# A change to a kernel

A Trainium2 kernel in raw Bass. Each change is traced through the code before it is run; then its result is given, and at the end why.

## The inputs

From the reference program:

~~~python
kernel_name = 'mk_gnn_resnorm_d4_gnn_r32_ba1c04'
~~~

The reference program's inputs, by name, type and shape:

~~~text
x: float32 [3125, 16]
src: int32 [103125]
dst: int32 [103125]
edge_attr_16: float32 [103125, 16]
edge_attr_4: float32 [103125, 4]
edge_type_8: int32 [103125]
edge_type_90: int32 [103125]
edge_weight1: float32 [103125, 1]
node_vec1: float32 [3125, 1]
L0_gnn_eps1: float32 []
L0_gnn_w1a: float32 [16, 16]
L0_gnn_b1a: float32 [16]
L0_gnn_w1b: float32 [16, 16]
L0_gnn_b1b: float32 [16]
L0_gnn_eps2: float32 []
L0_gnn_w2a: float32 [16, 16]
L0_gnn_b2a: float32 [16]
L0_gnn_w2b: float32 [16, 16]
L0_gnn_b2b: float32 [16]
L1_gnn_emb_w: float32 [16, 128]
L1_gnn_emb_b: float32 [128]
L1_gnn_edge_w1: float32 [4, 260, 128]
L1_gnn_edge_b1: float32 [4, 128]
L1_gnn_edge_w2: float32 [4, 128, 128]
L1_gnn_edge_b2: float32 [4, 128]
L1_gnn_node_w1: float32 [4, 256, 128]
L1_gnn_node_b1: float32 [4, 128]
L1_gnn_node_w2: float32 [4, 128, 128]
L1_gnn_node_b2: float32 [4, 128]
L1_gnn_out_w: float32 [128, 16]
L1_gnn_out_b: float32 [16]
L2_gnn_Ws: float32 [16, 16]
L2_gnn_Wa: float32 [1, 48]
L2_gnn_weight: float32 [30, 16, 16]
L2_gnn_w_comp: float32 [90, 30]
L3_gnn_W1: float32 [8, 16, 32]
L3_gnn_root1: float32 [16, 32]
L3_gnn_b1: float32 [32]
L3_gnn_W2: float32 [8, 32, 16]
L3_gnn_root2: float32 [32, 16]
L3_gnn_b2: float32 [16]
~~~

## The kernel

This version passes the check below. Parts that the changes do not touch are left out, as marked.

~~~python
from contextlib import ExitStack
import concourse.bass as bass
# ... lines 3 to 8 stand in the diff
AX = mybir.AxisListType
P = 128
N, FIN = 3125, 16
E = 103125
NB = -(-N // P)
NP = NB * P
G = 4
GE = G * P
NG = E // GE + NB
U = 4
NG = -(-NG // U) * U
K = NG // U
NT = NG * G
# ... lines 22 to 24 left out
W = 8
HID, L = 128, 4
NREL, NBAS, NTYPE = 90, 30, 8
# ... lines 28 to 33 stand in the diff
            return (st or ctx).enter_context(nc.sbuf_tensor(name, shape, dt))
        def dram(name, shape, dt=F32):
            return nc.dram_tensor(name, shape, dt, kind="Internal").ap()
        def sem(name):
            return ctx.enter_context(nc.semaphore(name))
        class Chain:
            def __init__(self, name):
                self.sem, self.n = sem(name), 0
            def __call__(self, eng, ins, by=1):
                self.n += by
                ins.then_inc(self.sem, by)
                eng.wait_ge(self.sem, self.n)
        class Signal:
            def __init__(self, name):
                self.sem, self.n = sem(name), 0
            def base(self, adds):
                at = self.n
                self.n += adds
                return at
        v_chain, a_chain, p_chain = Chain("v_chain"), Chain("a_chain"), Chain("p_chain")
        sp_dma, pool_dma, act_dma = Chain("sp_dma"), Chain("pool_dma"), Chain("act_dma")
        to_pe, from_pe = Signal("vector_to_pe"), Signal("pe_to_vector")
        to_act, from_act = Signal("vector_to_act"), Signal("act_to_vector")
        gate_passed = sem("gate_passed")
# ... lines 58 to 63 stand in the diff
        agg_d = {w: dram(f"agg_by_dst_{w}", [NG * P, w]) for w in (16, 32, 136, 256)}
        p_tab = dram("p_tab", [NP, HID])
        q_tab = dram("q_tab", [NP, HID])
        x_tab = dram("x_tab", [NP, FIN])
        h_tab = dram("h_tab", [NP, FIN])
# ... lines 69 to 71 left out
        ident = sb("ident", [P, P])
        iota_row = sb("iota_row", [P, P])
        iota_p = sb("iota_p", [P, 1])
# ... lines 75 to 77 left out
        tmp = sb("tmp", [P, NB, FIN])
# ... lines 79 to 88 left out
        src_d = sb("src_d", [P, NT], I32)
        rel_d = sb("rel_d", [P, NT], I32)
        loc_d = sb("loc_d", [P, NT])
        typ_d = sb("typ_d", [P, NT])
        hea_d = sb("hea_d", [P, NT])
        keep_d = sb("keep_d", [P, NG])
        last_d = sb("last_d", [P, NB], I32)
        nrm_d = sb("nrm_d", [P, NB, NTYPE])
# ... lines 97 to 102 stand in the diff
            for p0, p1 in ((0, full16), (full16, FULL)):
                v = src[p0 * T:p1 * T]
                v = v.rearrange("(p t) -> p t", t=T) if len(src.shape) == 1 else v.rearrange("(p t) k -> p t k", t=T)
                pairs.append((dst[p0:p1], v[:, lo:hi]))
            n = min(hi, TAIL) - lo
            if n > 0:
                v = src[FULL * T + lo:FULL * T + lo + n]
                v = v.rearrange("(p t) -> p t", p=1) if len(src.shape) == 1 else v.rearrange("(p t) k -> p t k", p=1)
                pairs.append((dst[FULL:FULL + 1, 0:n], v))
            return pairs
        with ExitStack() as st:
            ws = sb("ws", [FIN, FIN], F32, st)
# ... lines 115 to 120 stand in the diff
                @block.gpsimd
                def _(pool):
                    p_chain(pool, pool.memset(ident[:, :], 0.0))
                    p_chain(pool, pool.affine_select(out=ident[:, :], in_=ident[:, :], compare_op=ALU.not_equal,
# ... lines 125 to 130 left out
                def _(sp):
                    sp.wait_ge(s_init, 1)
                    with nc.allow_non_contiguous_dma(reason="small weights"):
                        sp_dma(sp, sp.dma_start(ws[:, :], a["L2_gnn_Ws"]), 16)
                        sp_dma(sp, sp.dma_start(wa[:, :], a["L2_gnn_Wa"].rearrange("a (k o) -> o (a k)", k=3)), 16)
                        full = (N // P) * P
                        sp_dma(sp, sp.dma_start(x[:, 0:N // P, :], a["x"][0:full, :].rearrange("(b p) f -> p b f", p=P)), 16)
                        sp_dma(sp, sp.dma_start(x[0:N - full, NB - 1, :], a["x"][full:N, :]), 16)
                        nv = a["node_vec1"].rearrange("n a -> (n a)")
# ... lines 140 to 151 stand in the diff
                    v_chain(dve, dve.tensor_scalar(wab[:, 0, :], ones16[:, :], wa[:, 1:2], None, ALU.mult))
                    dve.tensor_scalar(wab[:, 1, :], ones16[:, :], wa[:, 2:3], None, ALU.mult).then_inc(to_pe.sem, 1)
                    dve.wait_ge(from_pe.sem, b_fpe + 1)
                    v_chain(dve, dve.tensor_copy(a_rows[:, :, :], banks[0][:, 0:32].rearrange("p (k i) -> p k i", k=2)))
                    v_chain(dve, dve.tensor_copy(a_cols[:, :], banks[1][0:FIN, 0:3]))
                @block.tensor
                def _(pe):
                    pe.wait_ge(to_pe.sem, b_pe + 1)
                    pe.matmul(banks[0][:, 0:16], wab[:, 0, :], ws[:, :], start=True, stop=True)
                    pe.matmul(banks[0][:, 16:32], wab[:, 1, :], ws[:, :], start=True, stop=True)
                    pe.matmul(banks[1][0:FIN, 0:3], ws[:, :], wa[:, :], start=True, stop=True).then_inc(from_pe.sem, 1)
        with ExitStack() as st:
# ... lines 164 to 181 left out
            with ExitStack() as st2:
# ... lines 183 to 194 left out
                with nc.Block() as block:
                    @block.gpsimd
                    def _(pool):
# ... lines 198 to 202 left out
                        pool.iota(iota_g[:, :], [[1, NG]], base=0, channel_multiplier=0, **kw).then_inc(s_const, 1)
                    @block.sync
                    def _(sp):
                        sp.wait_ge(s_pad, 1)
                        with nc.allow_non_contiguous_dma(reason="records"):
# ... lines 208 to 211 left out
                            for lst in (list_s, list_d):
                                view = lst[0:P * NT, :].rearrange("(p t) w -> p t w", p=P)
                                for c in range(8):
                                    sp.dma_start(view[:, c * (NT // 8):(c + 1) * (NT // 8), :], padt[:, :, :]).then_inc(s_t8, 16)
# ... lines 216 to 222 left out
                    def _(pe):
                        pe.wait_ge(s_const, 1)
                        for k in range(2):
                            pe.wait_ge(s_cnt, k + 1)
                            pe.matmul(banks[0][:, 0:NB], tri[:, :], cnt[:, :], start=True, stop=True)
                            pe.matmul(banks[1][:, 0:NB], ones[:, :], cnt[:, :], start=True, stop=True).then_inc(s_tri, 1)
# ... lines 229 to 309 left out
            for k, (rec, lst) in enumerate(((rec_s, list_s), (rec_d, list_d))):
                with nc.Block() as block:
                    @block.vector
                    def _(dve):
                        def fill(i, h, wait):
# ... lines 315 to 317 left out
                            dve.tensor_copy(rpos[:, h, :], pos_i[k][:, bass.ds(i * 8 + h * 4, 4)]).then_inc(ring_ready, 1)
# ... lines 319 to 331 left out
                                                            ring[:, h, j, :], None).then_inc(scattered[h], 16)
                        for h in range(2):
                            pool.wait_ge(scattered[h], (k + 1) * (T // 8) * 64)
# ... lines 335 to 340 stand in the diff
                @block.sync
                def _(sp):
                    sp.dma_start(lt[:, :, :].rearrange("p t w -> p (t w)"),
                                 list_s[0:P * NT, :].rearrange("(p t) w -> p (t w)", p=P)).then_inc(s_l, 16)
                    sp.wait_ge(s_take, 1)
                    sp.wait_ge(s_tr, 10)
                    sp.dma_start(lt[:, :, :].rearrange("p t w -> p (t w)"),
                                 list_d[0:P * NT, :].rearrange("(p t) w -> p (t w)", p=P)).then_inc(s_l, 16)
# ... lines 349 to 354 stand in the diff
                    for r in range(5):
                        w = (0, 3, 4, 5, 6)[r]
                        for hf in range(2):
                            n = 2 * r + hf
                            if n >= 2:
                                pe.wait_ge(s_cp, n - 1)
                            for c in range(4):
# ... lines 362 to 367 stand in the diff
                    dve.tensor_copy(loc_s[:, :], lt[:, :, 0])
                    dve.tensor_copy(col_s[:, 0:NT], lt[:, :, 1].bitcast(I32))
                    dve.tensor_copy(w_s[:, :], lt[:, :, 2]).then_inc(s_take, 1)
                    for n in range(10):
                        dve.wait_ge(s_tr, n + 1)
                        dve.tensor_copy(rowbuf[0:C8, n // 2, 4 * (n % 2):4 * (n % 2) + 4, :],
                                        banks[n % 2][0:C8, :].rearrange("t (c p) -> t c p", c=4)).then_inc(s_cp, 1)
                    dve.wait_ge(s_l, 32)
                    dve.tensor_copy(loc_d[:, :], lt[:, :, 0])
                    dve.tensor_copy(src_d[:, 0:NT], lt[:, :, 1].bitcast(I32))
# ... lines 378 to 383 stand in the diff
        def there(k, h, lag=0):
            return not isinstance(k, int) or lag <= k * U + h < NG
        def turns(eng, step):
            for k in (0, 1):
                for h in range(U):
                    step(k, h)
            with eng.Fori(2, K - 1) as k:
                for h in range(U):
                    step(k, h)
            for h in range(U):
                step(K - 1, h)
# ... lines 395 to 411 stand in the diff
                oh = sb(f"oh{turn}", [P, U, G, P], F32, st)
                rhs = got if mode == "plain" else sb(f"rhs{turn}", [P, U, G, width], F32, st)
# ... lines 414 to 427 stand in the diff
                                                        IndirectOffsetOnAxis(ap=idx[:, h, j:j + 1], axis=0)).then_inc(d_got[h], 16)
                        turns(pool, gather)
                        for h in range(U):
                            pool.wait_ge(d_stored[h], 16 * (k0 + K))
# ... lines 432 to 437 left out
                    def _(sp):
                        def save_sum(k, h):
                            sp.wait_ge(d_acc, g0 + k * U + h + 1)
                            sp.dma_start(store[bass.ds((k * U + h) * P, P), :], acc[:, h, :]).then_inc(d_stored[h], 16)
# ... lines 442 to 466 stand in the diff
                                dve.wait_ge(d_sum, g0 + n - U + 1)
                            ins = dve.tensor_tensor(oh[:, h, :, :], iota_row[:, None, :].to_broadcast([P, G, P]),
                                                    loc_d[:, bass.ds(n * G, G)][:, :, None].to_broadcast([P, G, P]), ALU.is_equal)
                            if mode == "plain":
                                ins.then_inc(d_rhs, 1)
                                return
                            if typed:
                                dve.tensor_tensor(oh8[:, h, :, :], iota8[:, None, :].to_broadcast([P, G, NTYPE]),
                                                  typ_d[:, bass.ds(n * G, G)][:, :, None].to_broadcast([P, G, NTYPE]),
                                                  ALU.is_equal).then_inc(d_part, 1)
# ... lines 477 to 483 stand in the diff
                                        got[:, h, j, None, :].to_broadcast([P, NTYPE, f]),
# ... lines 485 to 491 stand in the diff
                            dve.tensor_tensor(rhs[:, h, :, 0:16], got[:, h, :, 0:16],
                                              gate[:, h, :, None].to_broadcast([P, G, 16]), ALU.mult).then_inc(d_rhs, 1)
                        def add(k, h):
                            n = k * U + h
                            dve.wait_ge(d_sum, g0 + n + 1)
                            if there(k, h, U):
                                dve.wait_ge(d_stored[h], 16 * (k0 + k))
# ... lines 499 to 516 stand in the diff
                @block.tensor
                def _(pe):
                    for c, (at, n) in enumerate(CH):
                        if c >= 2:
                            pe.wait_ge(to_pe.sem, b_cp + c - 1)
                        for j in range(n // P):
                            m = pe.transpose(banks[c % 2][0:f, j * P:(j + 1) * P], src[:, at // P + j, :], ident[:, :])
                        m.then_inc(from_pe.sem, 1)
                @block.vector
                def _(dve):
                    for c, (at, n) in enumerate(CH):
                        dve.wait_ge(from_pe.sem, b_tr + c + 1)
                        dve.tensor_copy(dst[0:f, at:at + n], banks[c % 2][0:f, 0:n]).then_inc(to_pe.sem, 1)
        def features(ws_, ins_, dst, m_, func, bias, add_to=None, mask=None):
            b_mm, b_ev = from_pe.base(len(CH)), from_act.base(len(CH))
            with nc.Block() as block:
                @block.tensor
                def _(pe):
                    for c, (at, n) in enumerate(CH):
                        if c >= 2:
                            pe.wait_ge(from_act.sem, b_ev + c - 1)
                        for q, (w_, i_) in enumerate(zip(ws_, ins_)):
                            m = pe.matmul(banks[c % 2][0:m_, 0:n], w_, i_[:, at:at + n], start=(q == 0), stop=(q == len(ws_) - 1))
                        m.then_inc(from_pe.sem, 1)
                @block.scalar
                def _(act):
                    for c, (at, n) in enumerate(CH):
                        act.wait_ge(from_pe.sem, b_mm + c + 1)
                        act.activation(dst[0:m_, at:at + n], banks[c % 2][0:m_, 0:n], func, bias=bias).then_inc(from_act.sem, 1)
# ... lines 546 to 556 left out
                def _(pe):
                    for b in range(NB):
                        for q, (i_, w_) in enumerate(pairs):
                            pe.matmul(banks[bank][:, b * m_:(b + 1) * m_], i_[:, b * P:(b + 1) * P], w_,
                                      start=(q == 0), stop=(q == len(pairs) - 1))
# ... lines 562 to 565 left out
        def layernorm(dve, b_act):
# ... lines 567 to 572 left out
            dve.tensor_scalar(var, var, 1.0 / FIN, EPS, ALU.mult, ALU.add).then_inc(to_act.sem, 1)
# ... lines 574 to 579 left out
        def load(pairs):
            with nc.Block() as block:
                @block.sync
                def _(sp):
                    with nc.allow_non_contiguous_dma(reason="small weights"):
                        for d, s_ in pairs:
                            sp.dma_start(d, s_).then_inc(sp_dma.sem, 16)
                            sp_dma.n += 16
                    sp.wait_ge(sp_dma.sem, sp_dma.n)
# ... lines 589 to 594 left out
        with ExitStack() as st:
# ... lines 596 to 601 left out
            agg = sb("agg0", [P, NB, FIN], F32, st)
            hT = sb("hT", [FIN, NP], F32, st)
            h1T = sb("h1T", [FIN, NP], F32, st)
            load([(w1a[:, :], a["L0_gnn_w1a"]), (w1b[:, :], a["L0_gnn_w1b"]), (w2a[:, :], a["L0_gnn_w2a"]),
                  (w2b[:, :], a["L0_gnn_w2b"]), (b1a[:, :], column(a["L0_gnn_b1a"])), (b2a[:, :], column(a["L0_gnn_b2a"])),
                  (b1b[:, :], spread(a["L0_gnn_b1b"], 16)), (b2b[:, :], spread(a["L0_gnn_b2b"], 16)),
# ... lines 608 to 614 stand in the diff
                        if layer == 0:
                            v_chain(dve, dve.tensor_scalar(eps[:, :], eps[:, :], 1.0, None, ALU.add))
                        v_chain(dve, dve.scalar_tensor_tensor(agg[:, :, :], h_in[:, :, :], eps[:, layer:layer + 1],
                                                              agg[:, :, :], ALU.mult, ALU.add))
# ... lines 619 to 625 left out
                        def _(dve):
                            v_chain(dve, dve.tensor_tensor(h[:, :, :], out0, row(bb_), ALU.add))
                            v_chain(dve, dve.tensor_scalar(h[:, :, :], h[:, :, :], 0.0, None, ALU.max))
# ... lines 629 to 631 left out
                with nc.Block() as block:
                    @block.vector
                    def _(dve):
# ... lines 635 to 637 left out
                        dve.tensor_tensor(h[:, :, :], h[:, :, :], each(mx), ALU.subtract).then_inc(to_act.sem, 1)
                        dve.wait_ge(from_act.sem, b_fr + 1)
                        dve.tensor_reduce(sm, tmp[:, :, :], AX.X, ALU.add).then_inc(to_act.sem, 1)
# ... lines 641 to 645 left out
                    def _(act):
                        act.wait_ge(to_act.sem, b_to + 1)
                        act.activation(tmp[:, :, :], h[:, :, :], ACT.Exp).then_inc(from_act.sem, 1)
                        act.wait_ge(to_act.sem, b_to + 2)
                        act.activation(stat[:, 2, :], stat[:, 1, :], ACT.Ln).then_inc(from_act.sem, 1)
                        root_step(act, b_to + 2)
        m_idx, m_oht, m_ohm, m_z1, m_h1, m_z2, m_z2b, m_h2, m_sum, m_acc = (
            sem("m_" + n) for n in ("idx", "oht", "ohm", "z1", "h1", "z2", "z2b", "h2", "sum", "acc"))
        m_got, m_ld, m_stored = ([sem(f"m_{n}{h}") for h in range(U)] for n in ("got", "ld", "stored"))
        def edge_mlp(layer, we, w2, b1, b2, agg):
            g0, k0 = layer * NG, layer * K
            with ExitStack() as st:
# ... lines 658 to 660 left out
                places = sb(f"places{layer}", [P, U, GE], F32, st)
# ... lines 662 to 668 left out
                with nc.Block() as block:
                    @block.gpsimd
                    def _(pool):
                        def gather(k, h):
                            n = k * U + h
                            if there(k, h, U):
                                pool.wait_ge(m_z1, g0 + n - U + 1)
                            pool.wait_ge(m_idx, g0 + n + 1)
# ... lines 677 to 681 left out
                        for h in range(U):
                            pool.wait_ge(m_stored[h], 16 * (k0 + K))
# ... lines 684 to 689 left out
                    def _(sp):
                        def fetch(k, h):
                            n = k * U + h
                            if there(k, h, U):
                                sp.wait_ge(m_z1, g0 + n - U + 1)
                                sp.wait_ge(m_oht, g0 + n - U + 1)
                            sp.dma_start(places[:, h, :], rows_s[0:1, bass.ds(n * GE, GE)].to_broadcast([P, GE])).then_inc(m_ld[h], 16)
                            sp.dma_start(eat[:, h, :], rows_s[1:5, bass.ds(n * GE, GE)]).then_inc(m_ld[h], 16)
                            row = sp.value_load(blk_s[0:1, bass.ds(n, 1)], min_val=0, max_val=NP - P)
                            sp.dma_start(pb[:, h, :], p_tab[bass.ds(row, P), :]).then_inc(m_ld[h], 16)
                        turns(sp, fetch)
                    @block.tensor
                    def _(pe):
                        def first(k, h):
                            n = k * U + h
                            if there(k, h, 2):
                                pe.wait_ge(m_h1, g0 + n - 1)
                            pe.wait_ge(m_ld[h], 48 * (k0 + k + 1))
                            pe.wait_ge(m_oht, g0 + n + 1)
# ... lines 709 to 711 left out
                            pe.wait_ge(m_got[h], 16 * G * (k0 + k + 1))
# ... lines 713 to 715 left out
                        def second(k, h):
                            n = k * U + h
                            if there(k, h, 2):
                                pe.wait_ge(m_z2b, g0 + n - 1)
                            pe.wait_ge(m_h1, g0 + n + 1)
# ... lines 721 to 723 left out
                        def sums(k, h):
                            n = k * U + h
                            if there(k, h, 2):
                                pe.wait_ge(m_acc, g0 + n - 1)
                            pe.wait_ge(m_ohm, g0 + n + 1)
                            pe.wait_ge(m_h2, g0 + n + 1)
# ... lines 730 to 732 left out
                        def step(k, h):
                            first(k, h)
                            if there(k, h, 1):
                                second(*moved(k, h, -1))
                            if there(k, h, 2):
                                sums(*moved(k, h, -2))
# ... lines 739 to 743 left out
                    def _(act):
                        def one(k, h):
                            n = k * U + h
                            if there(k, h, 2):
                                act.wait_ge(m_z2, g0 + n - 1)
                            act.wait_ge(m_z1, g0 + n + 1)
                            act.activation(h1[:, h % 2, :], banks[h % 2][:, 0:GE], ACT.Silu, bias=b1).then_inc(m_h1, 1)
                        def two(k, h):
                            n = k * U + h
                            if there(k, h, 2):
                                act.wait_ge(m_sum, g0 + n - 1)
                            act.wait_ge(m_z2b, g0 + n + 1)
                            act.activation(h2[:, h % 2, :, :], z2b[:, h % 2, :, :], ACT.Silu).then_inc(m_h2, 1)
                        def save_sum(k, h):
                            act.wait_ge(m_acc, g0 + k * U + h + 1)
                            act.dma_start(agg_s[bass.ds((k * U + h) * P, P), :], acc[:, h, :]).then_inc(m_stored[h], 16)
                        def step(k, h):
                            one(k, h)
                            if there(k, h, 1):
                                two(*moved(k, h, -1))
                            if there(k, h, 3):
                                save_sum(*moved(k, h, -3))
# ... lines 766 to 770 left out
                    def _(dve):
                        def indices(k, h):
                            if not there(k, h):
                                return
                            if there(k, h, U):
                                dve.wait_ge(m_got[h], 16 * G * (k0 + k))
                            dve.tensor_copy(qidx[:, h, :], col_s[:, bass.ds((k * U + h) * G, G)]).then_inc(m_idx, 1)
                        def build(k, h):
                            if not there(k, h):
                                return
                            if there(k, h, U):
                                dve.wait_ge(m_z1, g0 + k * U + h - U + 1)
# ... lines 783 to 809 left out
                        def step(k, h):
# ... lines 811 to 826 left out
        with ExitStack() as st:
# ... lines 828 to 831 left out
            agg = sb("agg1", [P, NB, HID], F32, st)
# ... lines 833 to 846 left out
                def _(dve):
                    v_chain(dve, dve.memset(maskT[:, :], 0.0))
# ... lines 849 to 853 left out
            for layer in range(L):
# ... lines 855 to 863 left out
                with nc.Block() as block:
                    @block.tensor
                    def _(pe):
                        for b in range(NB):
                            if b >= 2:
                                pe.wait_ge(to_pe.sem, b_cp + b - 1)
                            pe.matmul(banks[b % 2][:, 0:2 * HID], hT[:, b * P:(b + 1) * P],
                                      wpq[:, :, :].rearrange("p k f -> p (k f)"), start=True, stop=True).then_inc(from_pe.sem, 1)
                    @block.vector
                    def _(dve):
                        for b in range(NB):
# ... lines 875 to 877 left out
                            dve.tensor_copy(pq[:, b % 2, :, :], banks[b % 2][:, 0:2 * HID].rearrange("p (k f) -> p k f", k=2)).then_inc(to_pe.sem, 1)
# ... lines 879 to 895 left out
                def _(dve):
                    o = banks[0][:, 0:NB * FIN].rearrange("p (b f) -> p b f", b=NB)
                    v_chain(dve, dve.tensor_tensor(tmp[:, :, :], o, row(bout), ALU.add))
                    v_chain(dve, dve.tensor_tensor(tmp[:, :, :], tmp[:, :, :], each(nodev), ALU.mult))
                    v_chain(dve, dve.tensor_tensor(x[:, :, :], x[:, :, :], tmp[:, :, :], ALU.add))
                    layernorm(dve, b_fr)
                @block.scalar
                def _(act):
                    root_step(act, b_to)
        with ExitStack() as st:
# ... lines 906 to 911 left out
            agg = sb("agg2", [P, NB, 32], F32, st)
# ... lines 913 to 918 left out
                def _(pe):
                    pe.matmul(banks[0][0:NREL, 0:256], wcT[:, :], vv[:, :, :].rearrange("b i o -> b (i o)"), start=True, stop=True)
            with nc.Block() as block:
                @block.vector
                def _(dve):
                    v_chain(dve, dve.tensor_copy(gg[:, :, :], banks[0][0:NREL, 0:256].rearrange("r (i o) -> r i o", i=16)))
# ... lines 925 to 930 left out
                def _(dve):
                    v_chain(dve, dve.tensor_copy(wr[:, :, 0:16], wl[:, :, :]))
                    v_chain(dve, dve.tensor_copy(wr[:, :, 16:17], a_cols[:, None, 0:1].to_broadcast([FIN, NREL, 1])))
                    v_chain(dve, dve.tensor_tensor(tmp[:, :, :], x[:, :, :], a_rows[:, 1:2, :].to_broadcast([P, NB, FIN]), ALU.mult))
                    v_chain(dve, dve.tensor_reduce(s3[:, :], tmp[:, :, :], AX.X, ALU.add))
            YC = NREL * 17 // 3
            with nc.Block() as block:
# ... lines 938 to 947 left out
                def _(dve):
                    for b in range(NB):
                        if b >= 2:
                            dve.wait_ge(y_out[b % 2], 16 * (b // 2))
                        for c in range(3):
                            n = 3 * b + c
                            dve.wait_ge(from_pe.sem, b_mm + n + 1)
                            dve.tensor_copy(yb[:, b % 2, c * YC:(c + 1) * YC], banks[n % 6][:, 0:YC]).then_inc(to_pe.sem, 1)
# ... lines 956 to 967 left out
                def _(dve):
                    v_chain(dve, dve.tensor_tensor(tmp[:, :, :], agg[:, :, 16:32], each(s3), ALU.mult))
                    v_chain(dve, dve.tensor_tensor(tmp[:, :, :], tmp[:, :, :], agg[:, :, 0:16], ALU.add))
                    v_chain(dve, dve.tensor_tensor(x[:, :, :], x[:, :, :], tmp[:, :, :], ALU.add))
                    layernorm(dve, b_fr)
                @block.scalar
                def _(act):
                    root_step(act, b_to)
        with ExitStack() as st:
# ... lines 977 to 986 left out
            load([(w1[:, :], a["L3_gnn_W1"].rearrange("r i o -> (r i) o")), (r1[:, :], a["L3_gnn_root1"]),
                  (bb1[:, :], column(a["L3_gnn_b1"])),
                  (w2_[:, :, :], a["L3_gnn_W2"].rearrange("r i o -> (r i) o").rearrange("(c k) o -> k c o", c=2)),
                  (r2[:, :], a["L3_gnn_root2"]), (bb2[:, :], spread(a["L3_gnn_b2"], 16)),
# ... lines 991 to 997 stand in the diff
                        v_chain(dve, dve.tensor_scalar(nrm_d[:, :, :], agg[:, :, 128:136], 1.0, None, ALU.max))
                        v_chain(dve, dve.reciprocal(nrm_d[:, :, :], nrm_d[:, :, :]))
                        for b in range(NB):
# ... lines 1001 to 1007 left out
            with nc.Block() as block:
                @block.tensor
                def _(pe):
                    for b in range(NB):
                        m = pe.transpose(banks[b // 16][:, (b % 16) * 32:(b % 16 + 1) * 32], h3T[:, b * P:(b + 1) * P], ident[0:32, 0:32])
                        if b in (15, NB - 1):
                            m.then_inc(from_pe.sem, 1)
                @block.vector
                def _(dve):
                    dve.wait_ge(from_pe.sem, b_mm + 1)
                    dve.tensor_copy(h3[:, 0:16, :], banks[0][:, :].rearrange("p (b f) -> p b f", f=32))
                    dve.wait_ge(from_pe.sem, b_mm + 2)
                    dve.tensor_copy(h3[:, 16:NB, :], banks[1][:, 0:(NB - 16) * 32].rearrange("p (b f) -> p b f", f=32)).then_inc(to_pe.sem, 1)
# ... lines 1021 to 1024 left out
                def _(dve):
                    for b in range(NB):
                        v = mean[:, b, :].rearrange("p (r f) -> p r f", r=NTYPE)
                        dve.tensor_tensor(v, v, nrm_d[:, b, :, None].to_broadcast([P, NTYPE, 32]), ALU.mult)
# ... lines 1029 to 1034 left out
                def _(dve):
                    o = banks[0][:, 0:NB * FIN].rearrange("p (b f) -> p b f", b=NB)
                    v_chain(dve, dve.tensor_tensor(tmp[:, :, :], o, row(bb2), ALU.add))
                    v_chain(dve, dve.tensor_tensor(x[:, :, :], x[:, :, :], tmp[:, :, :], ALU.add))
                    layernorm(dve, b_fr)
                @block.scalar
                def _(act):
                    root_step(act, b_to)
# ... lines 1043 to 1062 left out
~~~

## The check

Each version is built for the chip and then run in the instruction-level simulator with its race detector on. The run must end, and the outputs must be finite and agree with the reference within bounds. A version can fail by a data race, a semaphore race, a deadlock, NaN or inf, wrong values, a read of memory that it has not written, or a refusal by the build. The simulator fills memory that was never written with NaN and refuses most reads of bytes that still belong to an earlier tile.

## Change 1, to the kernel above

~~~diff
--- before.py
+++ after.py
@@ -3,6 +3,7 @@
 from concourse import mybir
 from concourse.bass import IndirectOffsetOnAxis
 F32 = mybir.dt.float32
+BF16 = mybir.dt.bfloat16
 I32 = mybir.dt.int32
 ALU = mybir.AluOpType
 ACT = mybir.ActivationFunctionType
@@ -28,6 +29,9 @@
 NOWHERE = 999.0
 CH = [(c, min(512, NP - c)) for c in range(0, NP, 512)]
 EPS = 1e-5
+QB = P // FIN
+QN = -(-NB // QB)
+QM = [min(QB, NB - q * QB) * FIN for q in range(QN)]
 def gnn_kernel(nc, a, out):
     with ExitStack() as ctx:
         def sb(name, shape, dt=F32, st=None):
@@ -58,6 +62,7 @@
         def pool_gate(pool):
             pool.sem_inc(gate_passed, 1)
         list_s = dram("list_by_src", [P * NT + T, W])
+        rows_d = dram("rows_by_dst", [2, NT * P], BF16)
         list_d = dram("list_by_dst", [P * NT + T, W])
         rows_s = dram("rows_by_src", [5, NT * P])
         agg_s = dram("agg_by_src", [NG * P, HID])
@@ -97,6 +102,9 @@
         a_rows = sb("a_rows", [P, 2, FIN])
         a_cols = sb("a_cols", [FIN, 3])
         zero_row = sb("zero_row", [P, HID])
+        cand_blk = sb("cand_blk", [P, QN])
+        fold = sb("fold", [P, FIN])
+        parts = sb("parts", [P, 3, NB * FIN], BF16)
         banks = [ctx.enter_context(nc.psum_tensor(f"bank{i}", [P, 512], F32)) for i in range(8)]
         def by_edge(dst, src, lo=0, hi=T):
             pairs, full16 = [], FULL // 16 * 16
@@ -115,6 +123,7 @@
             wa = sb("wa", [FIN, 3], F32, st)
             wab = sb("wab", [FIN, 2, P], F32, st)
             ones16 = sb("ones16", [FIN, P], F32, st)
+            pint, pflt = sb("pint", [P, 3], I32, st), sb("pflt", [P, 3], F32, st)
             b_pe, b_fpe = to_pe.base(1), from_pe.base(1)
             s_init = sem("s_init")
             with nc.Block() as block:
@@ -140,12 +149,20 @@
                         sp_dma(sp, sp.dma_start(nodev[:, 0:N // P], nv[0:full].rearrange("(b p) -> p b", p=P)), 16)
                         sp_dma(sp, sp.dma_start(nodev[0:N - full, NB - 1:NB], nv[full:N].rearrange("(p a) -> p a", a=1)), 16)
                         sp_dma(sp, sp.dma_start(x_tab.rearrange("(b p) f -> p b f", p=P), x[:, :, :]), 16)
-                n_dma = sp_dma.n
+                n_dma, n_pool = sp_dma.n, p_chain.n
                 @block.vector
                 def _(dve):
                     v_chain(dve, dve.memset(x[:, :, :], 0.0))
                     v_chain(dve, dve.memset(zero_row[:, :], 0.0))
                     v_chain(dve, dve.memset(epst[:, :], EPS))
+                    dve.wait_ge(p_chain.sem, n_pool)
+                    v_chain(dve, dve.tensor_copy(pint[:, 0:1], iota_p[:, 0:1]))
+                    v_chain(dve, dve.tensor_scalar(pint[:, 1:2], pint[:, 0:1], FIN.bit_length() - 1, None, ALU.arith_shift_right))
+                    v_chain(dve, dve.tensor_scalar(pint[:, 2:3], pint[:, 0:1], FIN - 1, None, ALU.bitwise_and))
+                    v_chain(dve, dve.tensor_copy(pflt[:, :], pint[:, :]))
+                    for q in range(QN):
+                        v_chain(dve, dve.tensor_scalar(cand_blk[:, q:q + 1], pflt[:, 1:2], float(q * QB), None, ALU.add))
+                    v_chain(dve, dve.tensor_scalar(fold[:, :], iota_row[:, 0:FIN], pflt[:, 2:3], None, ALU.is_equal))
                     v_chain(dve, dve.memset(ones16[:, :], 1.0))
                     dve.memset(nodev[:, :], 0.0).then_inc(s_init, 1)
                     dve.wait_ge(sp_dma.sem, n_dma)
@@ -335,6 +352,9 @@
         with ExitStack() as st:
             lt = sb("lt", [P, NT, W], F32, st)
             rowbuf = sb("rowbuf", [P, 5, 8, P], F32, st)
+            rowbuf_d = sb("rowbuf_d", [P, 2, 8, P], BF16, st)
+            src_bits = sb("src_bits", [P, 2, NT], I32, st)
+            src_at = sb("src_at", [P, 2, NT], F32, st)
             s_l, s_take, s_tr, s_cp = sem("s_l"), sem("s_take"), sem("s_tr"), sem("s_cp")
             C8 = NT // 8
             with nc.Block() as block:
@@ -349,6 +369,9 @@
                     sp.wait_ge(s_cp, 10)
                     for r in range(5):
                         sp_dma(sp, sp.dma_start(rows_s[r, :].rearrange("(c t p) -> t c p", c=8, p=P), rowbuf[0:C8, r, :, :]), 16)
+                    sp.wait_ge(s_cp, 14)
+                    for r in range(2):
+                        sp_dma(sp, sp.dma_start(rows_d[r, :].rearrange("(c t p) -> t c p", c=8, p=P), rowbuf_d[0:C8, r, :, :]), 16)
                 @block.tensor
                 def _(pe):
                     pe.wait_ge(s_l, 16)
@@ -362,6 +385,14 @@
                                 m = pe.transpose(banks[n % 2][0:C8, c * P:(c + 1) * P],
                                                  lt[:, (4 * hf + c) * C8:(4 * hf + c + 1) * C8, w], ident[:, :])
                             m.then_inc(s_tr, 1)
+                    pe.wait_ge(s_take, 2)
+                    for n in range(10, 14):
+                        pe.wait_ge(s_cp, n - 1)
+                        for c in range(4):
+                            at = (4 * (n % 2) + c) * C8
+                            m = pe.transpose(banks[n % 2][0:C8, c * P:(c + 1) * P],
+                                             src_at[:, (n - 10) // 2, at:at + C8], ident[:, :])
+                        m.then_inc(s_tr, 1)
                 @block.vector
                 def _(dve):
                     dve.wait_ge(s_l, 16)
@@ -378,6 +409,13 @@
                     dve.tensor_copy(rel_d[:, 0:NT], lt[:, :, 2].bitcast(I32))
                     dve.tensor_copy(typ_d[:, :], lt[:, :, 3])
                     v_chain(dve, dve.tensor_copy(hea_d[:, :], lt[:, :, 4]))
+                    dve.tensor_scalar(src_bits[:, 0, :], src_d[:, :], P - 1, None, ALU.bitwise_and)
+                    v_chain(dve, dve.tensor_scalar(src_bits[:, 1, :], src_d[:, :], 7, None, ALU.arith_shift_right))
+                    dve.tensor_copy(src_at[:, :, :], src_bits[:, :, :]).then_inc(s_take, 1)
+                    for n in range(10, 14):
+                        dve.wait_ge(s_tr, n + 1)
+                        dve.tensor_copy(rowbuf_d[0:C8, (n - 10) // 2, 4 * (n % 2):4 * (n % 2) + 4, :],
+                                        banks[n % 2][0:C8, :].rearrange("t (c p) -> t c p", c=4)).then_inc(s_cp, 1)
         def moved(k, h, by):
             d, slot = divmod(h + by, U)
             return (k + d if d else k), slot
@@ -395,17 +433,37 @@
         d_idx, d_rhs, d_sum, d_acc, d_part = (sem("d_" + n) for n in ("idx", "rhs", "sum", "acc", "part"))
         d_got = [sem(f"d_got{h}") for h in range(U)]
         d_stored = [sem(f"d_stored{h}") for h in range(U)]
-        passes, parted = [0], [0]
-        def dst_pass(mode, table, idx_all, f, agg):
+        d_row = [sem(f"d_row{h}") for h in range(2)]
+        d_ohs, d_cand, d_masked, d_folded, d_picked = (sem("d_" + n) for n in ("ohs", "cand", "masked", "folded", "picked"))
+        done = dict(passes=0, part=0, idx=0, got=[0] * U, picked=0)
+        def dst_pass(mode, table, idx_all, f, agg, pick=False):
             width = dict(plain=f, msg=32, types=NTYPE * f + NTYPE, types_only=NTYPE * f)[mode]
             store = agg_d[width]
             typed = mode.startswith("types")
-            turn = passes[0]
-            passes[0] += 1
+            turn = done["passes"]
+            done["passes"] += 1
             g0, k0 = turn * NG, turn * K
-            pt0 = parted[0]
+            pt0 = done["part"]
             if mode != "plain":
-                parted[0] += NG
+                done["part"] += NG
+            picks = (1, 3) if pick else ()
+            gets = [h for h in range(U) if h not in picks]
+            per = len(gets)
+            i0, u0, m0 = done["idx"], list(done["got"]), done["picked"]
+            done["idx"] += K * per
+            for h in gets:
+                done["got"][h] += K
+            done["picked"] += K * len(picks)
+            def have_rows(eng, k, h):
+                if h in picks:
+                    eng.wait_ge(d_picked, m0 + k * 2 + h // 2 + 1)
+                else:
+                    eng.wait_ge(d_got[h], 16 * G * (u0[h] + k + 1))
+            def rows_used(eng, k, h):
+                if there(k, h, U):
+                    eng.wait_ge(d_sum if mode == "plain" else d_rhs, g0 + k * U + h - U + 1)
+            def picked_before(k, h, lag):
+                return not isinstance(k, int) or k * 2 + h // 2 >= lag
             with ExitStack() as st:
                 idx = sb(f"idx{turn}", [P, U, G], I32, st)
                 got = sb(f"got{turn}", [P, U, G, f], F32, st)
@@ -414,14 +472,21 @@
                 gate = sb(f"gate{turn}", [P, U, G], F32, st)
                 oh8 = sb(f"oh8{turn}", [P, U, G, NTYPE], F32, st)
                 acc = sb(f"acc{turn}", [P, U, width], F32, st)
+                if pick:
+                    rows = sb(f"rows{turn}", [P, 2, 2, GE], BF16, st)
+                    ohs = sb(f"ohs{turn}", [P, 2, GE], BF16, st)
+                    masked = sb(f"masked{turn}", [P, 2, QN, GE], F32, st)
+                sum_ring = 2 if pick else U
+                def sum_bank(h):
+                    return banks[h % sum_ring][:, 0:width]
                 with nc.Block() as block:
                     @block.gpsimd
                     def _(pool):
                         def gather(k, h):
-                            n = k * U + h
-                            if there(k, h, U):
-                                pool.wait_ge(d_sum if mode == "plain" else d_rhs, g0 + n - U + 1)
-                            pool.wait_ge(d_idx, g0 + n + 1)
+                            if h not in gets:
+                                return
+                            rows_used(pool, k, h)
+                            pool.wait_ge(d_idx, i0 + k * per + gets.index(h) + 1)
                             pool_gate(pool)
                             for j in range(G):
                                 pool.indirect_dma_start(got[:, h, j, :], None, table,
@@ -442,25 +507,95 @@
                         turns(sp, save_sum)
                     @block.tensor
                     def _(pe):
+                        def candidates(k, h):
+                            if h not in picks or not there(k, h):
+                                return
+                            m = m0 + k * 2 + h // 2
+                            pe.wait_ge(d_ohs, m + 1)
+                            for q in range(QN):
+                                if picked_before(k, h, 1):
+                                    pe.wait_ge(d_masked, QN * (m - 1) + q + 1)
+                                for part in range(3):
+                                    ins = pe.matmul(banks[2 + q][0:QM[q], 0:GE], parts[:, part, q * P:q * P + QM[q]], ohs[:, h // 2, :],
+                                                    start=(part == 0), stop=(part == 2))
+                                ins.then_inc(d_cand, 1)
+                        def folds(k, h):
+                            if h not in picks or not there(k, h):
+                                return
+                            m = m0 + k * 2 + h // 2
+                            if picked_before(k, h, 2):
+                                pe.wait_ge(d_picked, m - 1)
+                            pe.wait_ge(d_masked, QN * (m + 1))
+                            for j in range(G):
+                                for q in range(QN):
+                                    ins = pe.matmul(banks[6 + h // 2][:, j * FIN:(j + 1) * FIN],
+                                                    masked[0:QM[q], h // 2, q, j * P:(j + 1) * P], fold[0:QM[q], :],
+                                                    start=(q == 0), stop=(q == QN - 1))
+                            ins.then_inc(d_folded, 1)
                         def sums(k, h):
                             n = k * U + h
-                            if there(k, h, U):
-                                pe.wait_ge(d_acc, g0 + n - U + 1)
+                            if there(k, h, sum_ring):
+                                pe.wait_ge(d_acc, g0 + n - sum_ring + 1)
                             if mode == "plain":
-                                pe.wait_ge(d_got[h], 16 * G * (k0 + k + 1))
+                                have_rows(pe, k, h)
                             pe.wait_ge(d_rhs, g0 + n + 1)
                             for j in range(G):
-                                m = pe.matmul(banks[h][:, 0:width], oh[:, h, j, :], rhs[:, h, j, :], start=(j == 0), stop=(j == G - 1))
+                                m = pe.matmul(sum_bank(h), oh[:, h, j, :], rhs[:, h, j, :], start=(j == 0), stop=(j == G - 1))
                             m.then_inc(d_sum, 1)
-                        turns(pe, sums)
+                        def step(k, h):
+                            candidates(*moved(k, h, 2))
+                            folds(*moved(k, h, 1))
+                            sums(k, h)
+                        candidates(0, 1)
+                        turns(pe, step)
+                    @block.scalar
+                    def _(act):
+                        def fetch(k, h):
+                            if h not in picks or not there(k, h):
+                                return
+                            if picked_before(k, h, 2):
+                                act.wait_ge(d_masked, QN * (m0 + k * 2 + h // 2 - 1))
+                            for r in range(2):
+                                act.dma_start(rows[:, h // 2, r, :],
+                                             rows_d[r:r + 1, bass.ds((k * U + h) * GE, GE)].to_broadcast([P, GE])).then_inc(d_row[h // 2], 16)
+                        def take(k, h):
+                            fetch(*moved(k, h, U))
+                            rows_used(act, k, h)
+                            act.wait_ge(d_folded, m0 + k * 2 + h // 2 + 1)
+                            act.activation(got[:, h, :, :], banks[6 + h // 2][:, 0:G * FIN].rearrange("p (j f) -> p j f", j=G),
+                                           ACT.Copy).then_inc(d_picked, 1)
+                        if pick:
+                            for h in picks:
+                                fetch(0, h)
+                            turns(act, lambda k, h: take(k, h) if h in picks else None)
                     @block.vector
                     def _(dve):
+                        lead = 2 if pick else U - 1
                         def indices(k, h):
-                            if not there(k, h):
+                            if h not in gets or not there(k, h):
                                 return
                             if there(k, h, U):
-                                dve.wait_ge(d_got[h], 16 * G * (k0 + k))
+                                dve.wait_ge(d_got[h], 16 * G * (u0[h] + k))
                             dve.tensor_copy(idx[:, h, :], idx_all[:, bass.ds((k * U + h) * G, G)]).then_inc(d_idx, 1)
+                        def places(k, h):
+                            if h not in picks or not there(k, h):
+                                return
+                            m = m0 + k * 2 + h // 2
+                            if picked_before(k, h, 2):
+                                dve.wait_ge(d_cand, QN * (m - 1))
+                            dve.wait_ge(d_row[h // 2], 32 * (m0 // 2 + k + 1))
+                            dve.tensor_scalar(ohs[:, h // 2, :], rows[:, h // 2, 0, :], iota_p[:, 0:1], None, ALU.is_equal).then_inc(d_ohs, 1)
+                        def mask(k, h):
+                            if h not in picks or not there(k, h):
+                                return
+                            m = m0 + k * 2 + h // 2
+                            if picked_before(k, h, 2):
+                                dve.wait_ge(d_folded, m - 1)
+                            for q in range(QN):
+                                dve.wait_ge(d_cand, QN * m + q + 1)
+                                dve.scalar_tensor_tensor(masked[0:QM[q], h // 2, q, :], rows[0:QM[q], h // 2, 1, :],
+                                                         cand_blk[0:QM[q], q:q + 1], banks[2 + q][0:QM[q], 0:GE],
+                                                         ALU.is_equal, ALU.mult).then_inc(d_masked, 1)
                         def build(k, h):
                             n = k * U + h
                             if there(k, h, U):
@@ -477,7 +612,7 @@
                                 dve.wait_ge(d_part, pt0 + n + 1)
                                 if mode == "types":
                                     dve.tensor_copy(rhs[:, h, :, NTYPE * f:width], oh8[:, h, :, :])
-                                dve.wait_ge(d_got[h], 16 * G * (k0 + k + 1))
+                                have_rows(dve, k, h)
                                 for j in range(G):
                                     ins = dve.tensor_tensor(
                                         rhs[:, h, j, 0:NTYPE * f].rearrange("p (r f) -> p r f", r=NTYPE),
@@ -485,7 +620,7 @@
                                         oh8[:, h, j, :, None].to_broadcast([P, NTYPE, f]), ALU.mult)
                                 ins.then_inc(d_rhs, 1)
                                 return
-                            dve.wait_ge(d_got[h], 16 * G * (k0 + k + 1))
+                            have_rows(dve, k, h)
                             dve.tensor_copy(rhs[:, h, :, 16:32], got[:, h, :, 0:16])
                             dve.tensor_tensor(gate[:, h, :], got[:, h, :, 16], hea_d[:, bass.ds(n * G, G)], ALU.add).then_inc(d_part, 1)
                             dve.wait_ge(d_part, pt0 + n + 1)
@@ -499,18 +634,31 @@
                             if there(k, h, 1):
                                 dve.wait_ge(d_acc, g0 + n)
                             dve.scalar_tensor_tensor(acc[:, h, :], acc[:, (h - 1) % U, :], keep_d[:, bass.ds(n, 1)],
-                                                     banks[h][:, 0:width], ALU.mult, ALU.add).then_inc(d_acc, 1)
+                                                     sum_bank(h), ALU.mult, ALU.add).then_inc(d_acc, 1)
                         def step(k, h):
-                            indices(*moved(k, h, U - 1))
+                            indices(*moved(k, h, lead))
+                            places(*moved(k, h, 3))
+                            mask(*moved(k, h, 1))
                             build(k, h)
                             if there(k, h, 2):
                                 add(*moved(k, h, -2))
                         v_chain(dve, dve.memset(acc[:, U - 1, :], 0.0))
-                        for h in range(U - 1):
+                        for h in range(lead):
                             indices(0, h)
+                        places(0, 1)
                         turns(dve, step)
                         add(K - 1, U - 2)
                         add(K - 1, U - 1)
+        def split_parts(src, rest):
+            with nc.Block() as block:
+                @block.vector
+                def _(dve):
+                    v = [parts[:, q, :].rearrange("p (b f) -> p b f", b=NB) for q in range(3)]
+                    v_chain(dve, dve.tensor_copy(v[0], src[:, :, :]))
+                    v_chain(dve, dve.tensor_tensor(rest[:, :, :], src[:, :, :], v[0], ALU.subtract))
+                    v_chain(dve, dve.tensor_copy(v[1], rest[:, :, :]))
+                    v_chain(dve, dve.tensor_tensor(rest[:, :, :], rest[:, :, :], v[1], ALU.subtract))
+                    v_chain(dve, dve.tensor_copy(v[2], rest[:, :, :]))
         def turn_block(src, f, dst, extra=None):
             b_tr, b_cp = from_pe.base(len(CH)), to_pe.base(len(CH))
             with nc.Block() as block:
@@ -608,7 +756,8 @@
                   (eps[:, 0:1], a["L0_gnn_eps1"].to_broadcast([P, 1])), (eps[:, 1:2], a["L0_gnn_eps2"].to_broadcast([P, 1]))])
             for layer, (wa_, ba_, wb_, bb_) in enumerate(((w1a, b1a, w1b, b1b), (w2a, b2a, w2b, b2b))):
                 h_in = x if layer == 0 else h
-                dst_pass("plain", x_tab if layer == 0 else h_tab, src_d, FIN, agg)
+                split_parts(h_in, tmp)
+                dst_pass("plain", x_tab if layer == 0 else h_tab, src_d, FIN, agg, pick=True)
                 with nc.Block() as block:
                     @block.vector
                     def _(dve):
@@ -991,7 +1140,8 @@
                   (x_tab.rearrange("(b p) f -> p b f", p=P), x[:, :, :])])
             with ExitStack() as st2:
                 agg = sb("agg3", [P, NB, 136], F32, st2)
-                dst_pass("types", x_tab, src_d, 16, agg)
+                split_parts(x, tmp)
+                dst_pass("types", x_tab, src_d, 16, agg, pick=True)
                 with nc.Block() as block:
                     @block.vector
                     def _(dve):
~~~

### Trace

1. Hunk list.
 - Constants: BF16, QB=128//16=8, QN=ceil(25/8)=4, QM=[128,128,128,16].
 - DRAM `rows_d` [2, 116736] BF16.
 - SBUF `cand_blk` [128,4], `fold` [128,16], `parts` [128,3,400] BF16.
 - Setup block: `pint`, `pflt`, a DVE wait on `p_chain`.
 - List block: `rowbuf_d`, `src_bits`, `src_at`, with `s_take` to 2 and `s_tr`, `s_cp` to 14.
 - `dst_pass`: `pick` moves slots 1 and 3 from gather to matmul; new semaphores `d_row`, `d_ohs`, `d_cand`, `d_masked`, `d_folded`, `d_picked`; sums in banks 0-1, candidates in 2-5, folds in 6-7; a scalar stream.
 - `split_parts`, then three passes with `pick=True`.
 Derived: NB=25, NP=3200, NG=228, K=57, NT=912, C8=114.

2. Setup. `dve.wait_ge(p_chain.sem, n_pool)`: `n_pool` is read after the pool body is traced, just as `n_dma` is read after the sync body. Pool has no visible wait on vector, so no cycle. The iota lines are left out; that they go through `p_chain` is not visible. `pint` gets p, p>>4, p&15, each chained. `cand_blk[p,q]` = (p>>4)+8q and `fold[p,f]` = (f == p&15). `pint` is I32, so shift and AND are on integers.

3. List block, DVE. Does `src_bits` read `src_d` too early? The `src_d` copy has no increment, but the `hea_d` copy after it is chained, and the Vector queue is strict FIFO, so the wait on the later completion covers it. The `src_bits` pair is closed the same way before `src_at`. `s_take` goes 1 then 2 from the one engine; `sp` waits 1, PE waits 2.

4. List block, PE. n=10 writes bank 0 after `s_cp` ≥ 9, so copy n=8 is done. n=11 needs 10, n=12 needs 11, n=13 needs 12: always the copy two back. DVE waits `s_tr` n+1 and finishes at `s_cp` 14, which `sp` awaits before storing `rowbuf_d`. `lt` is reloaded after `s_tr` 10; the added transposes read `src_at`, not `lt`. Values up to 127 are exact in BF16.

5. Layout. Element (c t p) is column (c*114+t), partition p, so group n, position j*128+p is `src_d[p, n*4+j]`. `fetch` takes offset n*512, length 512: the same edges that the gather would have used.

6. Mathematics. `parts[:, part, q*128:...]` has contraction over node p and output column b'*16+f; `ohs` selects p = src&127. Candidate row is x[b*128+lo, f], with b = 8q+(row>>4). `mask` keeps it where src>>7 equals `cand_blk`. `folds` sums rows with equal p&15, giving [edge, f]. q=3 uses 16 rows on both sides (384:400), so no unwritten row of bank 5 is read. Three BF16 parts carry about 24 bits of x. Zero times non-selected nodes needs finite padding: `x` is memset, and later `x` and `h` are written over all 25 blocks by printed lines.

7. Operand rules. The mask has one PSUM input (candidates); `rows` is SBUF. Its output is SBUF. The ACT copy reads PSUM and writes SBUF in F32. Candidate output is 512 fp32, one bank. In folds each j opens with start and closes before the next j starts, and clearing bits keeps data, so four groups in a bank are sound. `split_parts` chains every instruction; `tmp` is scratch.

8. First trips, plain, m0=0. DVE: indices(0,0), places(0,1), then step(0,0): indices(0,2), places(0,3), mask(0,1), build(0,0). ACT: fetch(0,1), fetch(0,3), each 32 on its `d_row`. PE: candidates(0,1) after `d_ohs` 1; folds(0,1) after `d_masked` 4; sums(0,0). Next candidates(0,3) needs `d_ohs` 2, present, and `d_masked` 1..4, present. sums(0,1) needs `d_picked` 1. Does ACT stall first? take(0,1) starts with fetch(1,1), waiting `d_masked` 4, then `d_folded` 1: both met.

9. DVE step(0,2): indices(1,0) waits `d_got[0]` 64; places(1,1), m=2, waits `d_cand` 4 and `d_row[0]` 64, supplied by that fetch; mask(0,3) waits `d_cand` 5..8, issued after sums(0,0), which build(0,0) feeds. Then build(0,2), add(0,0). sums(0,2) wants `d_acc` 1: add(0,0) needs only `d_sum` 1. sums(0,3) wants `d_acc` 2, from add(0,1) at step(0,3), after build(0,3). No cycle.

10. Types mode, where build itself waits on picks. build(k,1) wants folds(k,1), PE step(k,0), after sums(k-1,3), which needs build(k-1,3) and add(k-1,1), both at DVE step(k-1,3). build(k,3) wants folds(k,3) at PE step(k,2), after sums(k,1), which needs add(k-1,3), run at DVE step(k,1). mask(k,3) precedes it at step(k,2); its candidates follow sums(k,0), needing add(k-1,2) from DVE step(k,0). Acyclic.

11. Slot reuse.
 - Bank 2+q: `d_masked` QN*(m-1)+q+1 is mask m-1, part q.
 - `ohs`: `d_cand` QN*(m-1) is all candidates through m-2.
 - `masked`: `d_folded` m-1 covers fold m-2.
 - Bank 6+: `d_picked` m-1 covers copy m-2.
 - `rows`: `d_masked` QN*(m-1) covers mask m-2, and the earlier places on the same FIFO engine.
 - `got`: `rows_used` waits `d_sum` in plain mode, `d_rhs` in types, the respective last reader.
 - Banks 0-1: `d_acc` g0+n-1 is add n-2.
 ACT and PE use different banks among 6 and 7 at any time.

12. Can `d_row` be met by mixed increments? The Trainium skill's DMA page warns about two in-flight DMAs sharing a semaphore. Here the wait is for both DMAs' total, and the next fetch of that slot is issued only after the mask of this one, so no later increment can fill it.

13. Last trip and pass bases. Fori covers k=2..55; step(55,3) issues candidates(56,1), step(55,2) places(56,1), take(55,h) fetches 56; k=57 is refused by `there`. Pass 1: m0=114, `d_row` base 32*57; third pick pass m0=228. `u0[1]`, `u0[3]` stay behind for picked passes, and `i0` grows by 114; unpicked passes use per=4 and bank ring 4, as before. Skipped initial waits refer to the previous pass, ended with its block.

14. Space: `masked` 16384, `rows` 4096, `ohs` 2048 bytes in the pass; totals cannot be formed from printed lines. Seven more semaphores.

15. Weighing: no fault was found. The riskiest new access is the candidate write to bank 2+q beside the DVE mask read, closed by `pe.wait_ge(d_masked, QN * (m - 1) + q + 1)`. Residual risk lies in unseen space and the left-out iota lines. The forecast is that the version should pass.

Verdict before the run: it passes the check (chance of passing: 83 in 100).

### Result

The version passed the check.

## Why change 1 passed

A near version failed with a data race:

~~~text
PsumBankConflict: PSUM bank conflict (core 0): DVE READ(bank0) and the earlier PE WRITE(bank0) both use PSUM bank 0, partitions 0-31, and nothing orders them: the earlier instruction is PE instruction #111 and engine DVE is only synchronized with PE instructions through #107.
Prior Instruction I-1827 :  PE Matmult out=[dt.float32@bank0_set+256:[[512, 128], [1, 16]]] in=[dt.float32@got0_set+112:[[256, 128], [1, 16]], dt.float32@oh0_set+896:[[2048, 128], [1, 128]]] start_tensor_calc=False stop_tensor_calc=True tile_size=(128, 128) tile_position=(0, 0)  update:S[d_sum]++1
[cut]
~~~

From that version to this one:

~~~diff
--- before.py
+++ after.py
@@ -477,6 +477,7 @@
                     ohs = sb(f"ohs{turn}", [P, 2, GE], BF16, st)
                     masked = sb(f"masked{turn}", [P, 2, QN, GE], F32, st)
+                sum_ring = 2 if pick else U
                 def sum_bank(h):
-                    return banks[h // 2][:, (h % 2) * 256:(h % 2) * 256 + width]
+                    return banks[h % sum_ring][:, 0:width]
                 with nc.Block() as block:
                     @block.gpsimd
@@ -534,6 +535,6 @@
                         def sums(k, h):
                             n = k * U + h
-                            if there(k, h, U):
-                                pe.wait_ge(d_acc, g0 + n - U + 1)
+                            if there(k, h, sum_ring):
+                                pe.wait_ge(d_acc, g0 + n - sum_ring + 1)
                             if mode == "plain":
                                 have_rows(pe, k, h)
~~~

The easiest place to break is PSUM for the sums, now squeezed into two banks because candidates take 2 to 5 and folds 6 and 7. The lines that keep it right are `return banks[h % sum_ring][:, 0:width]` and `pe.wait_ge(d_acc, g0 + n - sum_ring + 1)`. With `sum_ring` 2, sums n writes the other bank than sums n-1, and waits until add n-2, the last reader of its own bank, is done.

The near version put slots 0 and 1 in bank 0 and 2 and 3 in bank 1, at column 0 or 256, and waited only for add n-4. So sums 1 could write bank 0 while DVE read slot 0 there.

The message names the write: `bank0_set+256`, with `got0_set+112` (64+48) and `oh0_set+896` (512+384), is slot 1, j=3. The read's slot is not printed; likely it is add(0,0). `mask(0,3)` just before it waits for the candidates that precede the four sums matmuls, which fits #107 against #111.

The rule, that disjoint columns of one bank still collide, is on the Trainium skill's PSUM page; the message names the conflict by bank and partitions alone. Before the change `banks[h]` gave each slot its own bank.

On a chip. No chip run of this version is shown, and a pass in the simulator leaves that open.

The trace in hindsight. The forecast was right. Step 11 decided it: "Banks 0-1: `d_acc` g0+n-1 is add n-2". That wait is enough only because neighbouring sums alternate banks, which the trace did not spell out; in the near version's layout a wait of sums 1 for add 0, which is add n-1, would have ordered these two. Step 15 ranked the candidate banks as riskier. Step 2 rested on left-out lines for whether the iotas increment `p_chain`, and step 14 on an unseen space total; the pass settles both for the build and the simulator only.

To carry over. When a change packs accumulators into fewer PSUM banks, check for every bank that its next matmul is ordered against the engine reads of that bank in the same quadrant of partitions, including reads of other columns.
